# A change to a kernel

A Trainium2 kernel in Tile. Each change is traced through the code before it is run; then its result is given, and at the end why.

## The inputs

From the reference program:

~~~python
kernel_name = 'mk_xattn_ffn_d2_seqx_r8_ca89b7'
~~~

The reference program's inputs, by name, type and shape:

~~~text
x: float32 [64, 128, 128]
fside_BxSxS_0: float32 [64, 128, 128]
ctx_1024: float32 [64, 120, 128]
L0_xattn_Wq: float32 [128, 128]
L0_xattn_bq: float32 [128]
L0_xattn_Wk: float32 [128, 128]
L0_xattn_bk: float32 [128]
L0_xattn_Wv: float32 [128, 128]
L0_xattn_bv: float32 [128]
L0_xattn_Wp: float32 [128, 128]
L0_xattn_bp: float32 [128]
L0_ffn_wqkv: float32 [24, 128]
L0_ffn_w1: float32 [8, 704, 128]
L0_ffn_w2: float32 [8, 128, 352]
L1_xattn_W_q: float32 [128, 128]
L1_xattn_b_q: float32 [128]
L1_xattn_W_k: float32 [128, 128]
L1_xattn_b_k: float32 [128]
L1_xattn_W_v: float32 [128, 128]
L1_xattn_b_v: float32 [128]
L1_xattn_W_o: float32 [128, 128]
L1_xattn_b_o: float32 [128]
L1_ffn_Wg: float32 [8, 128]
L1_ffn_bg: float32 [8]
L1_ffn_W1: float32 [8, 64, 128]
L1_ffn_W2: float32 [8, 128, 64]
~~~

## The kernel

This version passes the check below. Parts that the changes do not touch are left out, as marked.

~~~python
from contextlib import ExitStack
import concourse.bass as bass
import concourse.tile as tile
from concourse import mybir
from concourse.masks import make_identity
from concourse._compat import with_exitstack
F32 = mybir.dt.float32
I32 = mybir.dt.int32
AF = mybir.ActivationFunctionType
ALU = mybir.AluOpType
AX = mybir.AxisListType
PSUM = bass.MemoryType.PSUM
ET = mybir.EngineType
ORDERED = {ET.PE, ET.Activation, ET.DVE, ET.Pool}
B = 64
GB = 4
NG = B // GB
S = 128
D = 128
H = 16
HD = 8
NV = 2
NS = 4
KF = 128
KC = 120
E = 8
ROW = D + E
F = 352
NF = 3
TT = 256
CAP = B * S + TT
NTL = (2 * B * S + E * (TT - 1)) // TT
GA = 10
NA = (2 * GA * GB * S - E * (TT - 1)) // TT
R = 64
EPS = 1e-5
SCALE = HD ** -0.5
BIG = 3.0e38
@with_exitstack
def transformer_kernel(ctx, tc, a, out):
    nc = tc.nc
    const = ctx.enter_context(tc.tile_pool(name="const", bufs=1))
    resid = ctx.enter_context(tc.tile_pool(name="resid", bufs=1))
    xg = []
    for g in range(NG):
        t = resid.tile([S, GB, D], F32, name=f"x_{g}", tag=f"x_{g}")
        xg.append(t)
    def load_x(g):
        nc.sync.dma_start(
            xg[g], a["x"][g * GB : (g + 1) * GB].rearrange("b p d -> p b d")
        )
    for g in range(4):
        load_x(g)
    ident = const.tile([128, 128], F32, name="ident")
    make_identity(nc, ident)
    power = const.tile([128, 1], F32, name="power")
    nc.vector.memset(power, -0.5)
    def load_const(name, shape, src):
        t = const.tile(shape, F32, name=f"c_{name}", tag=f"c_{name}")
        nc.sync.dma_start(t, src)
        return t
    def load_row(name, n):
        return load_const(name, [128, n], a[name].partition_broadcast(128))
    def attention_weights(p):
        return dict(
            wq=load_const(p + "wq", [D, NV, 128], a[p + "wq"]),
            wk=load_const(p + "wk", [D, NV, 128], a[p + "wk"]),
            wv=load_const(p + "wv", [D, D], a[p + "wv"]),
            wo=load_const(p + "wo", [D, D], a[p + "wo"]),
            bq=load_const(p + "bq", [128, NS], a[p + "bq"]),
            bk=load_const(p + "bk", [128, NV], a[p + "bk"]),
            bv=load_row(p + "bv", D),
            bo=load_row(p + "bo", D),
        )
    hmask = load_const("hmask", [128, 2], a["hmask"])
    l0 = attention_weights("a0_")
    stat = ctx.enter_context(tc.tile_pool(name="stat", bufs=4))
    rows = ctx.enter_context(tc.tile_pool(name="rows", bufs=2))
    class Norm:
        def __init__(self, n):
            self.mv = const.tile([S, B, 2], F32, name=f"mv_{n}", tag=f"mv_{n}")
            self.rstd = const.tile([S, B], F32, name=f"rstd_{n}", tag=f"rstd_{n}")
            self.n = n
            self.halves = {}
        def stats(self, b):
            if self.n < 2:
                if b % GB == 0:
                    self.halves[b // GB] = stat.tile(
                        [S, GB, 6], F32, name=f"st{self.n}", tag=f"st{self.n}", bufs=3
                    )
                nc.vector.bn_stats(self.halves[b // GB][:, b % GB, :], xg[b // GB][:, b % GB, :])
                return
            st = stat.tile([S, 6], F32, name="st", tag="st")
            nc.vector.bn_stats(st, xg[b // GB][:, b % GB, :])
            nc.vector.bn_aggr(self.mv[:, b, :], st)
        def put_together(self, g):
            st = self.halves[g]
            part = slice(g * GB, g * GB + GB)
            m, r = self.mv[:, part, 0], self.rstd[:, part]
            d = stat.tile([S, 2, GB], F32, name="d", tag="d")
# ... lines 101 to 110 left out
        def roots(self, b0, b1):
            if self.n < 2:
                for g in range(b0 // GB, b1 // GB):
                    self.put_together(g)
                return
            r = self.rstd[:, b0:b1]
            nc.gpsimd.tensor_scalar(r, self.mv[:, b0:b1, 1], EPS, 1.0, ALU.add, ALU.mult)
            nc.gpsimd.tensor_tensor(r, r, power.to_broadcast([S, b1 - b0]), ALU.pow)
            nc.gpsimd.tensor_scalar(
                self.mv[:, b0:b1, 0], self.mv[:, b0:b1, 0], -1.0, 1.0, ALU.mult, ALU.mult
            )
        def normed(self, g, pool=rows, bufs=1, width=D, xn=None, js=range(GB)):
            if xn is None:
                xn = pool.tile([S, GB, width], F32, name="xn", tag="xn", bufs=bufs)
            for j in js:
                b = g * GB + j
                nc.gpsimd.tensor_scalar(
                    xn[:, j, :D], xg[g][:, j, :], self.mv[:, b, 0:1], self.rstd[:, b : b + 1],
                    ALU.add, ALU.mult,
                )
            return xn
        def turned(self, made, pt, dst):
            for j in range(GB):
                nc.tensor.transpose(pt[:, j * S : (j + 1) * S], made[:, j, :D], ident)
            nc.scalar.copy(dst, pt)
    norms = [Norm(n) for n in range(4)]
    keep = ctx.enter_context(tc.tile_pool(name="keep", bufs=1))
    K2, VS, NM = [], [], []
    for s in range(2):
        k = keep.tile([128, NV, GB, KF + KC], F32, name=f"k2_{s}", tag=f"k2_{s}")
        K2.append(k)
        v = keep.tile([KF, GB, H // 2, 2, 32], F32, name=f"v_{s}", tag=f"v_{s}")
# ... lines 143 to 146 left out
        m = keep.tile([S, 2, 128], F32, name=f"nm_{s}", tag=f"nm_{s}")
        nc.gpsimd.memset(m, 0.0)
        NM.append(m)
    def keys_of(w, src, g, v, n0, pk):
        nc.tensor.matmul(
            pk[:, : GB * n0], lhsT=w["wk"][:, v, :],
            rhs=src.rearrange("d b k -> d (b k)"), start=True, stop=True,
        )
        nc.scalar.activation(
            K2[g % 2][:, v, :, 0:n0], pk[:, : GB * n0].rearrange("p (b k) -> p b k", b=GB),
            AF.Identity, bias=w["bk"][:, v : v + 1],
        )
# ... lines 159 to 172 left out
    def attention(layer, w, norm, first, aside):
        chunks = [(0, KF), (KF, KC)] if first else [(0, KC)]
        nc_ = len(chunks)
        nk = sum(n for _, n in chunks)
        n0 = chunks[0][1]
        with ExitStack() as es:
            work = es.enter_context(tc.tile_pool(name=f"work{layer}", bufs=2))
            banks = es.enter_context(tc.tile_pool(name=f"banks{layer}", bufs=8, space=PSUM))
            k2 = [t[:, :, :, :nk] for t in K2]
            vs = [[cv[0][:n0]] for cv in VS]
            if first:
                for s in range(2):
                    v = work.tile([128, GB, H // 2, 2, 32], F32, name="vc", tag="vc")
                    vs[s].append(v[:KC])
            nm = NM
            src, q4s, xnTs, ps_, pavs, pts, ots, normed = {}, {}, {}, {}, {}, {}, {}, {}
            def loads(g):
                n = KF if first else KC
                t = work.tile([D, GB, n], F32, name="kvT", tag="kvT")
                nc.sync.dma_start(t, a["fsideT" if first else "ctxT"][:, g * GB : (g + 1) * GB, :])
                src[g] = t
            def context(g):
                if first:
                    s = g % 2
                    for v in range(NV):
                        nc.sync.dma_start(
                            k2[s][:, v, :, KF:], a["ctx_k"][:, v, g * GB : (g + 1) * GB, :]
                        )
                    nc.sync.dma_start(
                        vs[s][1].rearrange("k b h i w -> k b (h i w)"),
                        a["ctx_v"][:, g * GB : (g + 1) * GB, :],
                    )
            def mtile():
                return banks.tile([128, 512], F32, name="bank", tag="bank")
            def prep_x(g):
                xnT = work.tile([D, GB * S], F32, name="xnT", tag="xnT", bufs=1)
                norm.turned(normed.pop(g), mtile(), xnT)
                xnTs[g] = xnT
                q4s[g] = work.tile([128, GB, NS, S], F32, name="q4", tag="q4", bufs=3)
            def prep_q(g, v):
                pq = mtile()
                nc.tensor.matmul(pq, lhsT=w["wq"][:, v, :], rhs=xnTs[g], start=True, stop=True)
                for i in range(2):
                    s = 2 * v + i
                    nc.scalar.activation(
                        q4s[g][:, :, s, :], pq.rearrange("p (b q) -> p b q", b=GB),
                        AF.Identity, bias=w["bq"][:, s : s + 1], scale=hmask[:, i : i + 1],
                    )
            def prep_k(g, v):
                keys_of(w, src[g], g, v, n0, mtile())
            def prep_v(g):
                values_of(w, src[g], g, n0, mtile())
            def prep_batch(j):
                if j == 0:
                    xnT = work.tile([D, GB * S], F32, name="xnT", tag="xnT", bufs=1)
                    xnTs[0] = xnT
                    q4s[0] = work.tile([128, GB, NS, S], F32, name="q4", tag="q4", bufs=3)
                made = aside.normed(j)
                cols = slice(j * S, (j + 1) * S)
                pt = mtile()
                nc.tensor.transpose(pt[:, :S], made[:, j, :D], ident)
                nc.scalar.copy(xnTs[0][:, cols], pt[:, :S])
                pq = mtile()
                for v in range(NV):
                    nc.tensor.matmul(
                        pq[:, v * S : (v + 1) * S], lhsT=w["wq"][:, v, :], rhs=xnTs[0][:, cols],
                        start=True, stop=True,
                    )
                for v in range(NV):
                    for i in range(2):
                        t = 2 * v + i
                        nc.scalar.activation(
                            q4s[0][:, j, t, :], pq[:, v * S : (v + 1) * S],
                            AF.Identity, bias=w["bq"][:, t : t + 1], scale=hmask[:, i : i + 1],
                        )
            def prep(it, half):
                g, j = it // GB + 1, it % GB
                if not first:
                    if g == 1:
                        if (j, half) == (2, 1):
                            prep_v(1)
                        elif j == 1:
                            prep_k(1, half)
                    elif g < NG:
                        pieces = (
                            (), (lambda: prep_k(g, 0), lambda: prep_k(g, 1)),
                            (lambda: prep_v(g), lambda: prep_x(g)),
                            (lambda: prep_q(g, 0), lambda: prep_q(g, 1)),
                        )[j]
                        if half < len(pieces):
                            pieces[half]()
                    return
                if it == half == 0:
                    norm_of(1)
                    prep_x(1)
                if (j, half) == (3, 1):
                    if g + 1 < NG:
                        prep_x(g + 1)
                elif g >= NG:
                    return
                elif half == 0 and j < 2:
                    prep_q(g, j)
                elif (j, half) == (1, 1):
                    prep_k(g, 0)
                elif (j, half) == (2, 1):
                    prep_v(g)
                elif (j, half) == (3, 0):
                    prep_k(g, 1)
            def max_bank(b, ra, v):
                g, j = divmod(b, GB)
                r = slice(32 * ra, 32 * ra + 32)
                slots = range(2 * v, 2 * v + 2) if first else range(NS)
                pa = mtile()[:, : len(slots) * nk].rearrange("q (s k) -> q s k", k=nk)
                def mm(u, s):
                    nc.tensor.matmul(
                        pa[:, u, :], lhsT=q4s[g][r, j, s, :], rhs=k2[g % 2][r, s // 2, j, :],
                        start=True, stop=True,
                    )
                half = len(slots) // 2
                parts = [
                    lambda p=p: [mm(u, s) for u, s in enumerate(slots) if u // half == p]
                    for p in range(2)
                ]
                def reduce():
                    nc.vector.tensor_reduce(
                        nm[b % 2][:, :, 32 * ra + 16 + v : 32 * ra + 18].rearrange("q i v -> q v i")[
                            :, : len(slots) // 2
                        ],
                        pa.rearrange("q (v i) k -> q v i k", i=2), AX.X, ALU.max, negate=True,
                    )
                return parts, reduce
            def score_bank(b, ra, c):
                g, j = divmod(b, GB)
                k0, n = chunks[c]
                r = slice(32 * ra, 32 * ra + 32)
                pb = mtile()
                def mm(v):
                    nc.tensor.matmul(
                        pb[:n, v * 256 : (v + 1) * 256],
                        lhsT=k2[g % 2][r, v, j, k0 : k0 + n],
                        rhs=q4s[g][r, j, 2 * v : 2 * v + 2, :].rearrange("p s q -> p (s q)"),
                        start=True, stop=True,
                    )
                def exp():
                    nc.scalar.activation(ps_[b][:n, c, ra, :], pb[:n], AF.Exp, scale=SCALE)
                return [lambda: mm(0), lambda: mm(1)], exp
            def round_(ba, bc, rnd):
                one, two = ((0, 2), (1, 3)) if rnd % 2 == 0 else ((1, 3), (0, 2))
                left = [max_bank(ba, ra, rnd // 2) for ra in one] if ba is not None else []
                right = [score_bank(bc, ra, rnd // 2) for ra in two] if bc is not None else []
                banks = [x for pair in zip(left, right) for x in pair] if left and right else left + right
                for u in range(2):
                    for parts, _ in banks:
                        parts[u]()
                for _, after_ in banks:
                    after_()
            def shift(b):
                g, j = divmod(b, GB)
                pm = mtile()[:, : 2 * S]
                for i in range(2):
                    nc.tensor.transpose(pm[:, i * S : (i + 1) * S], nm[b % 2][:, i, :], ident)
                q = q4s[g][:, j, :, :].rearrange("p (v i) q -> p v (i q)", i=2)
                nc.vector.tensor_tensor(
                    q, q, pm.unsqueeze(1).to_broadcast([128, NV, 2 * S]), ALU.add
                )
            def values(b, v):
                g, j = divmod(b, GB)
                if v == 0:
                    pavs[b] = mtile()
                pav = pavs[b]
                p = ps_[b]
                for i in range(2):
                    for c, (_, n) in enumerate(chunks):
                        for ra in range(4):
                            nc.tensor.matmul(
                                pav[32 * ra : 32 * ra + 32, v * S : (v + 1) * S],
                                lhsT=vs[g % 2][c][:, j, 4 * v + ra, i, :],
                                rhs=p[:n, c, ra, (2 * v + i) * S : (2 * v + i + 1) * S],
                                start=(i == 0 and c == 0), stop=(i == 1 and c == nc_ - 1),
                            )
            def out1(b):
                ov = rows.tile([128, NV * S], F32, name="ov", tag="ov")
                nc.scalar.copy(ov, pavs.pop(b)[:, : NV * S])
                ots[b] = ov
            def out2(b):
                ov = ots.pop(b)
                pt = mtile()
                for v in range(NV):
                    nc.tensor.transpose(pt[:, v * 128 : (v + 1) * 128], ov[:, v * S : (v + 1) * S], ident)
                pt = pt[:, : NV * 128].rearrange("q (h w) -> q h w", w=16)
                rs = stat.tile([S, H], F32, name="rs", tag="rs")
                nc.vector.reciprocal(rs, pt[:, :, HD])
                o = rows.tile([S, H, HD], F32, name="o", tag="o")
                nc.vector.tensor_tensor(
                    o, pt[:, :, 0:HD], rs.unsqueeze(2).to_broadcast([S, H, HD]), ALU.mult
                )
                pts[b] = o
            def out3(b):
                pt = mtile()
                nc.tensor.transpose(pt[:, :S], pts.pop(b).rearrange("q h d -> q (h d)"), ident)
                oT = rows.tile([D, S], F32, name="oT", tag="oT")
                nc.scalar.copy(oT, pt[:, :S])
                oTs[b] = oT
            def out4(b):
                po = mtile()
                nc.tensor.matmul(po[:, :D], lhsT=oTs.pop(b), rhs=w["wo"], start=True, stop=True)
                pos_[b] = po
            def out5(b):
                xr = xg[b // GB][:, b % GB, :]
                nc.vector.tensor_tensor(xr, xr, pos_.pop(b)[:, :D], ALU.add)
                aside.made(b)
            def norm_of(g):
                if g < NG:
                    normed[g] = norm.normed(g)
                    nc.gpsimd.tensor_tensor(
                        xg[g], xg[g], w["bo"].unsqueeze(1).to_broadcast([S, GB, D]), ALU.add
                    )
            if first:
                loads(0)
                context(0)
                yield
                norm_of(0)
                prep_k(0, 0)
                prep_k(0, 1)
                prep_v(0)
                prep_x(0)
                prep_q(0, 0)
                prep_q(0, 1)
            else:
                prep_batch(0)
            loads(1)
            oTs, pos_ = {}, {}
            for it in range(B + (4 if first else 5)):
                def on(back, *steps):
                    b = it - back
                    if 0 <= b < B:
                        for f in steps:
                            f(b)
                def rounds(*which):
                    ba = it if it < B else None
                    bc = it - 2 if 0 <= it - 2 < B else None
                    for r in which:
                        if ba is not None or bc is not None:
                            round_(ba, bc, r)
                if first and it % GB == 2:
                    norm_of(it // GB + 2)
                if 2 <= it <= B + 1:
                    ps_[it - 2] = work.tile([128, nc_, 4, 512], F32, name="p", tag="p")
                on(3, lambda b: values(b, 0), lambda b: values(b, 1), out1)
                if it % GB == 0 and 0 < it // GB + 1 < NG:
                    if it:
                        loads(it // GB + 1)
                if it % GB == 2 and it // GB + 1 < NG:
                    context(it // GB + 1)
                rounds(0, 1)
                if first:
                    on(3, out2)
                    on(4, out4, out5)
                    on(1, shift)
                    aside.ahead(it)
                    prep(it, 0)
                    aside.call(it, mtile)
                    rounds(2, 3)
                    on(3, out3)
                    prep(it, 1)
                    aside.call(it, mtile)
                    aside.end(it, work, mtile)
                else:
                    if it < GB - 1:
                        prep_batch(it + 1)
                    prep(it, 0)
                    on(4, out3)
                    on(3, out2)
                    on(5, out4)
                    prep(it, 1)
                    on(1, shift)
                    on(5, out5)
                    aside.ahead(it)
                    if it == GB - 1 or it > GB and it % GB == 1:
                        norm_of(it // GB + 1)
                    if it == 1:
                        nc.gpsimd.tensor_tensor(
                            xg[0], xg[0], w["bo"].unsqueeze(1).to_broadcast([S, GB, D]), ALU.add
                        )
                    if it == GB - 1:
                        prep_x(1)
                        prep_q(1, 0)
                        prep_q(1, 1)
                    aside.fetch_for(it)
                    aside.call(it, mtile)
                    aside.call(it, mtile)
                ps_.pop(it - 3, None)
                yield
            aside.rest(mtile)
    QM = 2 * GB
    order = const.tile([128, E], F32, name="order")
    for e in range(E):
        nc.vector.memset(order[:, e : e + 1], float(E - e))
    class Router:
        def __init__(self, pool, layer, norm, nlog, wr, logits, chosen, xnT_of, parts, when=(7, 8)):
            self.rp = pool
            self.norm, self.nlog, self.wr = norm, nlog, wr
            self.when, self.layer = when, layer
            self.logits, self.chosen, self.xnT_of, self.parts = logits, chosen, xnT_of, parts
            self.lg, self.rows, self.mtile, self.t = {}, {}, None, -1
            self.done, self.last, self.probe = 0, [], None
            self.gens = [self.back(), self.front(), self.sent()]
            self.due = [0, 0, 0]
        def call(self, probe, mtile):
            self.mtile, self.probe = mtile, probe
            self.t += 1
            for k, gen in enumerate(self.gens):
                if self.due[k] <= self.t:
                    self.due[k] = next(gen, 1 << 30)
        def rest(self, mtile):
            self.mtile = mtile
            self.t = 1 << 20
            while min(self.due) < 1 << 30:
                self.call(None, mtile)
        def sent(self):
            while self.last or min(self.due[:2]) < 1 << 30:
                if self.last:
                    self.last.pop(0)(self.probe)
                yield self.t + (2 if self.t < 2 * B else 1)
        def front(self):
            for q, gs in enumerate(self.parts):
                for u, g in enumerate(gs):
                    made_at, at = self.when
                    yield 2 * (GB * g + made_at)
                    self.norm.roots(GB * g, GB * g + GB)
                    made = self.norm.normed(g, self.rp, 6, ROW)
                    yield 2 * (GB * g + at)
                    xnT = self.xnT_of(g)
                    self.norm.turned(made, self.mtile(), xnT)
                    yield 2 * (GB * g + at) + 1
                    if u == 0:
                        self.lg[q] = self.rp.tile([S, QM, 3 * E], F32, name="lg", tag="lg", bufs=2)[
                            :, :, : self.nlog
                        ]
                        self.rows[q] = []
                    self.rows[q].append(made)
                    pl = self.mtile()[:, : GB * self.nlog]
                    for j in range(GB):
                        nc.tensor.matmul(
                            pl[:, j * self.nlog : (j + 1) * self.nlog],
                            lhsT=xnT[:, j * S : (j + 1) * S], rhs=self.wr, start=True, stop=True,
                        )
                    nc.vector.tensor_copy(
                        self.lg[q][:, u * GB : u * GB + GB, :],
                        pl.rearrange("p (b l) -> p b l", b=GB),
                    )
                self.done = q + 1
        def back(self):
            for q, gs in enumerate(self.parts):
                while self.done <= q:
                    yield 0
                n = len(gs) * GB
                lg = self.lg.pop(q)[:, :n, :]
                l = []
                yield from self.logits(self, lg, n, l)
                yield from self.best(l[0], n, l)
                yield from self.chosen(self, gs[0] * GB, n, self.rows.pop(q), *l[1:])
        def tl(self, name, n, w=E):
            return self.rp.tile([S, QM, w], F32, name=name, tag=name)[:, :n, :]
        def best(self, lg, n, l):
            tl = self.tl
            def wide(x):
                return x.to_broadcast([S, n, E])
            order_b = order.unsqueeze(1).to_broadcast([S, n, E])
            def first_at(l, m, name):
                eq = tl("eq", n)
                nc.vector.tensor_tensor(eq, l, wide(m), ALU.is_equal)
                nc.vector.tensor_tensor(eq, eq, order_b, ALU.mult)
                at = tl("at", n, 1)
                nc.vector.tensor_reduce(at, eq, AX.X, ALU.max)
                one = tl(name, n)
                nc.vector.tensor_tensor(one, order_b, wide(at), ALU.is_equal)
                return one
            m1, m2 = tl("m1", n, 1), tl("m2", n, 1)
            nc.vector.tensor_reduce(m1, lg, AX.X, ALU.max)
            yield 0
            one1 = first_at(lg, m1, "one1")
# ... lines 555 to 557 left out
            rest = tl("rest", n)
            nc.vector.tensor_tensor(rest, lg, cap, ALU.min)
            nc.vector.tensor_reduce(m2, rest, AX.X, ALU.max)
            yield 0
# ... lines 562 to 568 left out
        def shares(self, e2, n, of=1.0):
            s1, s2 = self.tl("s1", n, 1), self.tl("s2", n, 1)
            nc.vector.tensor_scalar(s1, e2, 1.0 / of, 1.0 / of, ALU.mult, ALU.add)
            nc.vector.reciprocal(s1, s1)
            nc.vector.tensor_tensor(s2, e2, s1, ALU.mult)
            return s1, s2
    def logits0(rt, mix, n, l):
# ... lines 576 to 579 left out
        p = rt.rp.tile([S, QM, E, E], F32, name="pp", tag="pp")[:, :n]
# ... lines 581 to 596 left out
    def logits1(rt, lg, n, l):
        nc.vector.tensor_tensor(lg, lg, bg.unsqueeze(1).to_broadcast([S, n, E]), ALU.add)
        l.append(lg)
        yield 0
    hbm = ctx.enter_context(tc.tile_pool(name="hbm", bufs=1, space=bass.MemoryType.DRAM))
    xs = hbm.tile([E * CAP, ROW], F32, name="xs", tag="xs")
    ys = hbm.tile([NTL * TT, D], F32, name="ys", tag="ys")
    place = ctx.enter_context(tc.tile_pool(name="place", bufs=1))
    at = place.tile([S, B, 2], I32, name="at", tag="at")
    posns = place.tile([S, 2, B], F32, name="posns", tag="posns")
    chosen = place.tile([S, 2, B, E], F32, name="chosen", tag="chosen")
    spacer = place.tile([1, 1], F32, name="spacer", tag="spacer")
    zero = place.tile([S, 2, ROW], F32, name="zero", tag="zero")
# ... lines 610 to 615 left out
    AFTER = mybir.DependencyInfo(mybir.DependencyClass.Sync, mybir.DependencyReason.DATA)
    DEEP = 4
    scatters = []
    def behind(ins, earlier):
        for e in earlier:
            tc.add_manual_dep(ins.ins, e.ins.name, AFTER, reason="rows of one array")
    def scatter(probe, j, k, xn):
        if probe is None:
            nc.gpsimd.memset(spacer, 0.0)
        else:
            nc.gpsimd.tensor_copy(spacer, probe)
        s = nc.gpsimd.indirect_dma_start(
            xs, bass.IndirectOffsetOnAxis(at[:, j, k : k + 1], 0), xn, None
        )
        if scatters:
            tc.declare_no_dep(s.ins, group="scatters", reason="rows of their own")
        behind(s, [scatters[-DEEP] if len(scatters) >= DEEP else spare])
        tc.add_to_no_dep_group("scatters", s.ins)
        scatters.append(s)
    def dispatch(rt, q0, n, made, one1, one2, e2):
# ... lines 636 to 638 left out
        for k, (one, share) in enumerate(zip((one1, one2), rt.shares(e2, n))):
            nc.gpsimd.tensor_copy(chosen[:, k, q0 : q0 + n, :], one)
            nc.gpsimd.tensor_tensor(two[k], one, share.to_broadcast([S, n, E]), ALU.mult)
        for u, xn in enumerate(made):
# ... lines 643 to 651 left out
        counts = rt.rp.tile([S, 2, E, QM], F32, name="counts", tag="counts")[:, :, :, :n]
        nc.vector.tensor_copy(counts, pm.rearrange("p u q e -> p u e q"))
        yield 0
        sums = rt.rp.tile([S, 1 + E * QM], F32, name="sums", tag="sums")[:, : 1 + E * n]
        nc.vector.memset(sums[:, 0:1], 0.0)
        flat = rt.rp.tile([S, E * QM], F32, name="flat", tag="flat")[:, : E * n]
# ... lines 658 to 663 left out
        start = rt.rp.tile([S, E], F32, name="start", tag="start")
        nc.vector.tensor_tensor(start, filled[-1] if filled else first_row, low[:, :, 0], ALU.subtract)
        after = place.tile([S, E], F32, name=f"filled_{q0}", tag=f"filled_{q0}")
        nc.vector.tensor_tensor(after, start, high[:, :, n - 1], ALU.add)
        filled.append(after)
        yield 0
        row = rt.rp.tile([S, E, QM], F32, name="row", tag="row")[:, :, :n]
# ... lines 671 to 678 left out
        for j in range(n):
            rt.last.append(lambda probe, j=j: [scatter(probe, q0 + j, k, made[j // GB][:, j % GB, :]) for k in range(2)])
    lists_ = ctx.enter_context(tc.tile_pool(name="lists", bufs=1))
    back = place.tile([S, B, 2], I32, name="back", tag="back")
    def small(name, shape, dt=F32):
        return lists_.tile(shape, dt, name=name, tag=name)
    TILES = {}
    def value(ap, most):
        return nc.values_load(
            ap, engines=(ET.SP,), min_val=0, max_val=most,
            skip_runtime_bounds_check_because="it is clamped where it is made",
        )
    def tiles_before(top, name, more):
# ... lines 692 to 694 left out
        if not more:
            nc.vector.tensor_scalar(count, count, float(TT - 1), None, ALU.subtract)
        used = small("used", shape)
        nc.vector.tensor_tensor(
# ... lines 699 to 703 left out
    def summed(nt, name):
        begin = small(f"begin_{name}", [S, 1 + E])
        nc.vector.memset(begin[:, 0:1], 0.0)
        nc.vector.tensor_tensor_scan(begin[:, 1:], nt, zero[:, 0, :E], 0.0, ALU.add, ALU.add)
        return begin
    def tile_list(name, n, begin, off):
# ... lines 710 to 719 left out
        yield
        nc.vector.tensor_scalar(te, te, 1.0, None, ALU.subtract)
        nc.vector.tensor_tensor(ge, ge, off[0:1, :].unsqueeze(1).to_broadcast(shape), ALU.mult)
        yield
        nc.vector.tensor_reduce(tr, ge, AX.X, ALU.max)
        nc.vector.tensor_tensor(none, t, begin[0:1, E:].to_broadcast([1, n]), ALU.is_ge)
        nc.vector.tensor_scalar(none, none, float(E * CAP), None, ALU.mult)
        yield
        nc.vector.scalar_tensor_tensor(tr, t, float(TT), tr, ALU.mult, ALU.add)
        nc.vector.tensor_tensor(tr, tr, none, ALU.add)
        nc.vector.tensor_scalar(tr, tr, float(E * CAP - TT), None, ALU.min)
        yield
        te_i, tr_i = small(f"te_i_{name}", [1, n], I32), small(f"tr_i_{name}", [1, n], I32)
# ... lines 733 to 735 left out
        yield
    def lists():
        while len(filled) < GA // 2:
            yield
        nt = tiles_before(filled[GA // 2 - 1], "a", False)
        yield
        begin_a = summed(nt, "a")
        off = small("off_a", [S, E])
        nc.vector.scalar_tensor_tensor(off, begin_a[:, :E], -float(TT), first_row, ALU.mult, ALU.add)
        yield
        yield from tile_list("a", NA, begin_a, off)
        while len(filled) < NG // 2:
            yield
        top = filled[-1]
        nt = tiles_before(top, "b", True)
        yield
        in_a, cut = small("in_a", [S, E]), small("cut", [S, 1 + E])
        nc.vector.tensor_scalar(cut, begin_a, float(NA), None, ALU.min)
        nc.vector.tensor_tensor(in_a, cut[:, 1:], cut[:, :E], ALU.subtract)
        nc.vector.tensor_tensor(nt, nt, in_a, ALU.subtract)
        begin_b = summed(nt, "b")
        yield
        off, two = small("off_b", [S, E]), small("two", [S, E])
        nc.vector.tensor_tensor(two, in_a, begin_b[:, :E], ALU.subtract)
        nc.vector.scalar_tensor_tensor(off, two, float(TT), first_row, ALU.mult, ALU.add)
        top_i = small("top_i", [1, E], I32)
        nc.vector.tensor_copy(top_i, top[0:1, :])
        TILES["top"] = top_i
        yield
        yield from tile_list("b", NTL - NA, begin_b, off)
        first, more, move = small("first", [S, E]), small("more", [S, E]), small("move", [S, E])
        nc.vector.scalar_tensor_tensor(first, in_a, float(TT), first_row, ALU.mult, ALU.add)
        nc.vector.scalar_tensor_tensor(move, begin_a[:, :E], float(TT), first_row, ALU.mult, ALU.subtract)
        nc.vector.tensor_tensor(more, two, begin_a[:, :E], ALU.add)
        nc.vector.tensor_scalar(more, more, float(NA), -float(TT), ALU.subtract, ALU.mult)
        for k in range(2):
            got = []
            for n, col in enumerate((first, move, more)):
                yield
                prod, by = small("prod", [S, B, E]), small(f"by_{n}", [S, B])
                nc.vector.tensor_tensor(
                    prod, chosen[:, k], col.unsqueeze(1).to_broadcast([S, B, E]), ALU.mult
                )
                yield
                nc.vector.tensor_reduce(by, prod, AX.X, ALU.add)
                got.append(by)
            yield
            at_, move_, more_ = got
            nc.vector.tensor_tensor(at_, posns[:, k], at_, ALU.is_ge)
            nc.vector.tensor_tensor(more_, more_, at_, ALU.mult)
            nc.vector.tensor_tensor(move_, move_, more_, ALU.add)
            nc.vector.tensor_tensor(back[:, :, k], move_, posns[:, k], ALU.add)
    SLOTS = 5
    def tile_stage(work, mtile):
        w_of, x_of, xT_of, hT_of, share_of, y_of = {}, {}, {}, {}, {}, {}
        probes = [None]
        zeros_left = list(range(E))
        def slot(t):
            if t % SLOTS < 3:
                s = work.tile([128, GB, NS, S], F32, name="q4", tag="q4", bufs=3)
                return s.rearrange("p b s q -> p (b s q)")
            s = work.tile([128, GB, H // 2, 2, 32], F32, name="vc", tag="vc")
            return s.rearrange("p b h i w -> p (b h i w)")
        def fetch(t):
            name, u = ("a", t) if t < NA else ("b", t - NA)
            te_i, tr_i = TILES[name]
            e = value(te_i[:, u : u + 1], E - 1)
# ... lines 803 to 821 left out
                    )
            w_of[t], x_of[t], share_of[t], y_of[t] = w, x, share, y
        def zeros(e):
            r = value(TILES["top"][:, e : e + 1], E * CAP - TT)
            z = nc.sync.dma_start(xs[bass.ds(r, TT)].rearrange("(h p) d -> p h d", p=S), zero)
            tc.declare_no_dep(z.ins, group="scatters", reason="rows of no token")
            tc.add_to_no_dep_group("scatters", z.ins)
        def turn(t):
            x = x_of.pop(t)
            pt = mtile()[:, :TT]
            for h in range(2):
                nc.tensor.transpose(pt[:, h * S : (h + 1) * S], x[:, h, :], ident)
            nc.scalar.copy(xT_of[t], pt)
        def hidden(t):
            w, xT = w_of[t], xT_of.pop(t)
            p = work.tile([128, 2, 4, 512], F32, name="p", tag="p").rearrange("p c a n -> p (c a n)")
            hT = p[:, : NF * TT].rearrange("p (c t) -> p c t", c=NF)
            for c in range(NF):
                ph = mtile().rearrange("p (u t) -> p u t", u=2)
                for u in range(2):
                    nc.tensor.matmul(
                        ph[:, u, :], lhsT=w[:, c, u * 128 : (u + 1) * 128], rhs=xT, start=True, stop=True
                    )
                sa = p[:, (NF + c) * TT : (NF + c + 1) * TT]
                nc.scalar.activation(sa, ph[:, 0, :], AF.Silu)
                nc.vector.tensor_tensor(hT[:, c, :], sa, ph[:, 1, :], ALU.mult)
            hT_of[t] = hT
        def project(t):
            w, hT = w_of.pop(t), hT_of.pop(t)
            po = mtile()[:, : 2 * D].rearrange("p (h d) -> p h d", h=2)
            for h in range(2):
                for c in range(NF):
                    nc.tensor.matmul(
                        po[:, h, :], lhsT=hT[:, c, h * S : (h + 1) * S], rhs=w[:, c, 256:],
                        start=(c == 0), stop=(c == NF - 1),
                    )
            y, share = y_of.pop(t), share_of.pop(t)
            for h in range(2):
                nc.vector.tensor_scalar(y[:, h, :], po[:, h, :], share[:, h, :], None, ALU.mult)
            nc.sync.dma_start(ys[t * TT : (t + 1) * TT].rearrange("(h p) d -> p h d", p=S), y)
            probes.append(y[0:1, 0, 0:1])
        def between(t):
            rt = aside0.router
            if min(rt.due) < 1 << 30:
                for _ in range(2):
                    rt.call(probes[-1], mtile)
            elif zeros_left and "top" in TILES:
                zeros(zeros_left.pop(0))
            next(aside0.steps, None)
            if t == NA:
                kvT = work.tile([D, GB, KF], F32, name="kvT", tag="kvT")
                kvT = kvT.rearrange("d b k -> d (b k)")[:, : GB * KC]
                kvT = kvT.rearrange("d (b k) -> d b k", b=GB)
                nc.sync.dma_start(kvT, a["ctxT"][:, 0:GB, :])
                probes[0] = kvT
            for v in range(NV):
                if t == NA + 6 + 2 * v:
                    keys_of(l1, probes[0], 0, v, KC, mtile())
            if t == NA + 10:
                values_of(l1, probes[0], 0, KC, mtile())
        for t in range(2):
            fetch(t)
            yield
        yield
        fetch(2)
        turn(0)
        for t in range(NTL):
            if t + 1 < NTL:
                turn(t + 1)
            hidden(t)
            if t:
                project(t - 1)
            if t + 3 < NTL:
                if t + 3 == NA:
                    assert len(filled) == NG // 2 and not zeros_left
                    for _ in aside0.steps:
                        pass
                fetch(t + 3)
            if t > 2:
                between(t)
            yield
        project(NTL - 1)
    LAG = 4
    class Ahead:
        def ahead(self, it):
            for b in range(*((4, 8), (8, 12), (12, 13), (13, 14))[it] if it < 4 else (it + 10, it + 11)):
                if b < B:
                    self.lead(b)
    class Aside0(Ahead):
        def __init__(self):
            parts = [(2 * k, 2 * k + 1) for k in range(NG // 2)]
            self.steps = lists()
            self.router = Router(rp, 0, norms[1], 3 * E, wr0, logits0, dispatch, self.xnT_of, parts)
        def xnT_of(self, g):
            return self.router.rp.tile([D, GB * S], F32, name="xnT", tag="xnT", bufs=1)
        def lead(self, b):
            norms[0].stats(b)
            if b % GB == GB - 1:
                norms[0].roots(b + 1 - GB, b + 1)
        def made(self, b):
            norms[1].stats(b)
        def call(self, it, mtile):
            b = min(it - LAG, B - 1)
            probe = None if b < 0 else norms[1].halves[b // GB][0:1, b % GB, 1:2]
            self.router.call(probe, mtile)
            next(self.steps, None)
        def end(self, it, work, mtile):
            if it == B - 2:
                self.tiles = tile_stage(work, mtile)
            if it >= B - 2:
                next(self.tiles)
        def rest(self, mtile):
            for _ in self.tiles:
                pass
    wr0 = load_const("wqkvT", [D, 3 * E], a["wqkvT"])
    upper = load_const("upper", [128, 128], a["upper"])
    ones = load_const("ones", [128, 128], a["ones"])
    first_row = load_row("first_row", E)
    rp = ctx.enter_context(tc.tile_pool(name="route", bufs=1))
    aside0 = Aside0()
    steps = attention(0, l0, norms[0], True, aside0)
    next(steps)
    for b in range(GB):
        aside0.lead(b)
    next(steps)
    for g in range(4, NG):
        load_x(g)
    l1 = attention_weights("a1_")
    wr1 = load_const("wgT", [D, E], a["wgT"])
    bg = load_row("bg", E)
    lw1 = load_const("lw1T", [D, E * R], a["lw1T"])
    steps256 = load_row("steps256", CAP // TT)
    tiles = load_const("tiles", [1, NTL], a["tiles"])
    select = load_const("select", [128, 4, 128], a["select"])
    lw2 = load_const("lw2T", [128, 4, D], a["lw2T"].rearrange("(c p) d -> p c d", p=128))
    with tc.manual_schedule(engines=ORDERED):
        for _ in range(B - 2):
            next(steps)
    with tc.manual_schedule(engines=ORDERED | {ET.SP}):
        for _ in steps:
            pass
    class Aside1:
        def __init__(self, pool):
            self.pool, self.got, self.b, self.xn = pool, {}, 0, None
            self.xnTs, self.gates, self.ready = {}, [], []
            for k in range(2):
                t = pool.tile([S, QM, 32], F32, name=f"gates_{k}", tag=f"gates_{k}")
                nc.gpsimd.memset(t, 0.0)
                self.gates.append(t)
            parts = [(2 * k, 2 * k + 1) for k in range(GA // 2)] + [(g,) for g in range(GA, NG)]
            self.router = Router(
                rp, 1, norms[3], E, wr1, logits1, self.weigh, self.xnT_of, parts, (8, 9)
            )
            self.work = self.experts()
        def fetch(self, n):
            for b in range(self.b, min(self.b + n, B)):
                if b % 2 == 0:
                    self.got[b // 2] = self.pool.tile([S, 2, 2, D], F32, name="yb", tag="yb", bufs=5)
                y = self.got[b // 2]
                for k in range(2):
                    nc.gpsimd.indirect_dma_start(
                        y[:, k, b % 2, :], None, ys,
                        bass.IndirectOffsetOnAxis(back[:, b, k : k + 1], 0),
                    )
            self.b = min(self.b + n, B)
        def lead(self, b):
            if b % 2 == 0:
                j, y = b % GB, self.got.pop(b // 2)
                x = xg[b // GB][:, j : j + 2, :]
                for k in range(2):
                    nc.gpsimd.tensor_tensor(x, x, y[:, k], ALU.add)
            norms[2].stats(b)
            if b < GB:
                if b % 2:
                    norms[2].roots(b - 1, b + 1)
                    self.xn = norms[2].normed(0, xn=self.xn, js=(b % GB - 1, b % GB))
            elif b % GB == GB - 1:
                norms[2].roots(b + 1 - GB, b + 1)
        def normed(self, j):
            return self.xn
        def made(self, b):
            norms[3].stats(b)
        def ahead(self, it):
            for b in ((2, 3), (), (4, 5), (6, 7), (8, 9), (10, 11))[it] if it < 6 else (it + 6,):
                if b < B:
                    self.lead(b)
        def fetch_for(self, it):
            self.fetch(2 if it < 5 else 1)
        def xnT_of(self, g):
            self.xnTs[g] = self.pool.tile([D, GB * S], F32, name="xnT", tag="xnT", bufs=4)
            return self.xnTs[g]
        def weigh(self, rt, q0, n, made, one1, one2, e2):
            t = self.gates[0]
            self.gates.reverse()
            for one, s in zip((one1, one2), rt.shares(e2, n, 2.0)):
                nc.vector.tensor_tensor(one, one, s.to_broadcast([S, n, E]), ALU.mult)
            nc.vector.tensor_tensor(t[:, :n, :E], one1, one2, ALU.add)
            for u in range(n // GB):
                self.ready.append((q0 // GB + u, t[:, u * GB : u * GB + GB, :]))
            yield 0
        def experts(self):
            for g in range(NG):
# ... lines 1024 to 1029 left out
                gT = self.pool.tile([128, S], F32, name="gT", tag="gT", bufs=1)
                nc.scalar.copy(gT, pt)
                xnT = self.xnTs.pop(g)
                hT = self.pool.tile([128, 4, GB * S], F32, name="h1", tag="h1", bufs=1)
# ... lines 1034 to 1051 left out
                for j0 in range(0, GB, 2):
# ... lines 1053 to 1065 left out
                    yield
        def call(self, it, mtile):
            self.mtile = mtile
            self.router.call(None, mtile)
            self.half = not getattr(self, "half", True)
            if self.half:
                next(self.work, None)
        def rest(self, mtile):
            self.mtile = mtile
            while next(self.work, self) is not self:
                for _ in range(3):
                    self.router.call(None, mtile)
    with ExitStack() as es:
        aside1 = Aside1(es.enter_context(tc.tile_pool(name="yb", bufs=1)))
# ... lines 1080 to 1083 left out
        with tc.manual_schedule(engines=ORDERED):
            for _ in attention(1, l1, norms[2], False, aside1):
                pass
def _laid_out(inp):
    import numpy as np
    A = {k: np.asarray(v) for k, v in inp.items()}
    def padded_w(w):
        p = np.zeros((w.shape[0], NV, 4, 32), np.float32)
        p[..., : 2 * HD] = w.reshape(-1, NV, 4, 2 * HD)
        return p.reshape(-1, NV, 128)
    def slots_b(b):
        p = np.zeros((4, 32, NV, 2), np.float32)
        for i in range(2):
            p[:, i * HD : (i + 1) * HD, :, i] = b.reshape(NV, 4, 2, HD)[:, :, i].transpose(1, 2, 0)
        return p.reshape(128, NS)
    def keys_b(b):
        p = padded_w(b.reshape(1, D)).reshape(NV, 4, 32).copy()
        for v in range(NV):
            p[v, :, 2 * HD + v] = 1.0
        return p.reshape(NV, 128).T
# ... lines 1104 to 1155 left out
def kernel(**inputs):
# ... lines 1157 to 1160 left out
    for name, v in _laid_out(inputs).items():
        arrays[f"in_{name}"] = v
        args[name] = nc.dram_tensor(
            f"in_{name}", v.shape, mybir.dt.from_np(v.dtype), kind="ExternalInput"
        ).ap()
    out = nc.dram_tensor("out_x", (B, S, D), F32, kind="ExternalOutput").ap()
# ... lines 1167 to 1171 left out
~~~

## The check

Each version is built for the chip and then run in the instruction-level simulator with its race detector on. The run must end, and the outputs must be finite and agree with the reference within bounds. A version can fail by a data race, a semaphore race, a deadlock, NaN or inf, wrong values, a read of memory that it has not written, or a refusal by the build. The simulator fills memory that was never written with NaN and refuses most reads of bytes that still belong to an earlier tile. Tile gives a tile its slot at its first write; tiles of one tag take their slots in the order in which the code first writes them, while other ready work may be reordered; a deadlock over slots is found when the kernel is built. The race detector takes semaphore waits and drains, with what follows from them, as order. Queue order serves between TensorE's matmuls and transposes, except in the row-tile case below; on another engine it does not order a compute instruction's write after an earlier compute instruction's read, whatever the distance. It also counts as data races, when nothing orders them, two engines on one PSUM bank and 32-partition quadrant, reads included; two matmuls from different row tiles of one tiling mode into one bank and quadrant; and two Pool instructions in which different Q7 cores both read or both write the same 16 partitions, the cores being counted from each operand's start partition. A wait on an engine's compute instruction covers its earlier compute instructions. Most reads of SBUF or PSUM bytes last written under another tensor's name are refused, padding included.

## Change 1, to the kernel above

~~~diff
--- before.py
+++ after.py
@@ -262,7 +262,7 @@
                         if half < len(pieces):
                             pieces[half]()
                     return
-                if it == half == 0:
+                if (it, half) == (0, 1):
                     norm_of(1)
                     prep_x(1)
                 if (j, half) == (3, 1):
@@ -270,8 +270,11 @@
                         prep_x(g + 1)
                 elif g >= NG:
                     return
-                elif half == 0 and j < 2:
+                elif half == 0 and j < 2 and it:
                     prep_q(g, j)
+                elif (it, half) == (1, 1):
+                    prep_q(g, 0)
+                    prep_k(g, 0)
                 elif (j, half) == (1, 1):
                     prep_k(g, 0)
                 elif (j, half) == (2, 1):
@@ -361,6 +364,7 @@
                     nc.tensor.transpose(pt[:, v * 128 : (v + 1) * 128], ov[:, v * S : (v + 1) * S], ident)
                 pt = pt[:, : NV * 128].rearrange("q (h w) -> q h w", w=16)
                 rs = stat.tile([S, H], F32, name="rs", tag="rs")
+                aside.probe = rs[0:1, 0:1]
                 nc.vector.reciprocal(rs, pt[:, :, HD])
                 o = rows.tile([S, H, HD], F32, name="o", tag="o")
                 nc.vector.tensor_tensor(
@@ -427,13 +431,13 @@
                 rounds(0, 1)
                 if first:
                     on(3, out2)
+                    prep(it, 0)
+                    rounds(2, 3)
+                    on(1, shift)
+                    on(3, out3)
+                    aside.call(it, mtile)
                     on(4, out4, out5)
-                    on(1, shift)
                     aside.ahead(it)
-                    prep(it, 0)
-                    aside.call(it, mtile)
-                    rounds(2, 3)
-                    on(3, out3)
                     prep(it, 1)
                     aside.call(it, mtile)
                     aside.end(it, work, mtile)
@@ -469,7 +473,7 @@
     for e in range(E):
         nc.vector.memset(order[:, e : e + 1], float(E - e))
     class Router:
-        def __init__(self, pool, layer, norm, nlog, wr, logits, chosen, xnT_of, parts, when=(7, 8)):
+        def __init__(self, pool, layer, norm, nlog, wr, logits, chosen, xnT_of, parts, when=(7.5, 8)):
             self.rp = pool
             self.norm, self.nlog, self.wr = norm, nlog, wr
             self.when, self.layer = when, layer
@@ -901,7 +905,6 @@
                 between(t)
             yield
         project(NTL - 1)
-    LAG = 4
     class Ahead:
         def ahead(self, it):
             for b in range(*((4, 8), (8, 12), (12, 13), (13, 14))[it] if it < 4 else (it + 10, it + 11)):
@@ -910,7 +913,7 @@
     class Aside0(Ahead):
         def __init__(self):
             parts = [(2 * k, 2 * k + 1) for k in range(NG // 2)]
-            self.steps = lists()
+            self.steps, self.probe = lists(), None
             self.router = Router(rp, 0, norms[1], 3 * E, wr0, logits0, dispatch, self.xnT_of, parts)
         def xnT_of(self, g):
             return self.router.rp.tile([D, GB * S], F32, name="xnT", tag="xnT", bufs=1)
@@ -921,9 +924,7 @@
         def made(self, b):
             norms[1].stats(b)
         def call(self, it, mtile):
-            b = min(it - LAG, B - 1)
-            probe = None if b < 0 else norms[1].halves[b // GB][0:1, b % GB, 1:2]
-            self.router.call(probe, mtile)
+            self.router.call(self.probe, mtile)
             next(self.steps, None)
         def end(self, it, work, mtile):
             if it == B - 2:
~~~

### Trace

**1. Hunks, in order.**
- `prep`, first test: `norm_of(1)` and `prep_x(1)` move from (it 0, half 0) to (0, 1). Touches rows `xn` (bufs 1), work `xnT` (bufs 1), `q4` (bufs 3), `xg[1]`.
- `prep`, branches: `prep_q(g, j)` now needs `it` nonzero; (1, 1) calls `prep_q(g, 0)` and `prep_k(g, 0)`.
- `out2`: `aside.probe = rs[0:1, 0:1]`. Tag `rs`, pool `stat`, bufs 4.
- Main loop, `first` branch: new order is out2, prep half 0, rounds(2, 3), shift, out3, call, out4, out5, ahead, prep half 1, call. Touches banks (bufs 8), `oT` (bufs 2), `nm`, `q4`.
- Router default `when` becomes (7.5, 8).
- `LAG` removed; `Aside0` gains `self.probe = None`, and `call` passes it on.

**2. Does group 1 normalise before its statistics exist?** `ahead(0)` runs `lead` for 4 to 7, with `roots(4, 8)` at b = 7. It now follows prep(0, 0) and precedes prep(0, 1). `norm_of(1)` sits in the latter, so `mv` and `rstd` of group 1 are traced first. The statistics also precede the `bo` addition to `xg[1]`, as they must. Later groups: `norm_of(2)` at it 2 follows `ahead(1)` (8 to 11); `norm_of(3)` at it 6 follows lead(15) at it 5; the last, `norm_of(15)` at it 54, needs lead(63), made at it 53. Closed.

**3. Is every query and key piece of group 1 still produced, and only after its input?**
- prep(0, 0): j = 0, but `it` is 0, so nothing runs.
- prep(0, 1): `xnTs[1]` and `q4s[1]` are made; no later branch matches.
- prep(1, 0): `prep_q(1, 1)`.
- prep(1, 1): the new branch, `prep_q(1, 0)` and `prep_k(1, 0)`. It shadows the old (1, 1) branch but contains that work.
- prep(2, 1): `prep_v(1)`; prep(3, 0): `prep_k(1, 1)`; prep(3, 1): `prep_x(2)`.

All are traced before `max_bank(4, ...)` at it 4. For it 4, prep_q(2, 0); for it 5, prep_q(2, 1) and prep_k(2, 0): the old path. At it 60 to 63, g = 16 and nothing is made. The four slots s of `q4s[1]` are all written, merely v = 1 before v = 0.

**4. Do the single-buffered tiles still turn over?** Rows `xn`: `norm_of(0)` with `prep_x(0)` before the loop, `norm_of(1)` and `prep_x(1)` together at it 0, `norm_of(2)` at it 2 and `prep_x(2)` at it 3. One holder at a time. `xnT`: group 0's last reader is the pre-loop `prep_q(0, 1)`; group 1's is `prep_q(1, 0)` at it 1; group 2's write is at it 3. `q4` has three slots: group 3 first writes at it 8, and group 0's last score is b = 3 at it 5. No new write waits on a later reader.

**5. Can moved rounds or shift see half-made maxima?** At it, rounds write `nm[it % 2]`, while `shift(it - 1)` reads `nm[(it - 1) % 2]`, complete after rounds(2, 3) of the previous trip. That side is rewritten at it + 1, after the shift. The scores at it use batch it - 2, shifted in trip it - 1. Trip 1: shift(0). Trip 2: score of batch 0, already shifted. Trip 64: shift(63), score 62; trip 65: score 63. The max of batch `it` reads its own j of `q4`, unshifted until trip it + 1. Values and order hold.

**6. Are keys overwritten under a reader?** prep half 0 writes `prep_k(g, 1)` at it = 4g - 1, whereas group g - 2, sharing `K2[g % 2]`, has its last score at 4g - 3. `prep_k(g, 0)` runs at 4g - 3, half 1, which still follows rounds(2, 3) of that trip. The move leaves both orders intact.

**7. `oT` has two slots and out3 now precedes out4. Does it starve?** Trip 4: out3(1) writes `oT` for batch 1 while `oT` for batch 0 awaits out4(0) later in the trip. Two live tiles, two slots. Trip 5: out3(2) needs batch 0's slot, whose reader out4(0) was traced in trip 4. The last, trip 67, does only out4(63). With the ordered engines following the code, the slot's reader always comes earlier, so there is no cycle. `o` and `ov` keep their order.

**8. Banks.** A round holds four tiles; shift, out3 and out4/out5 each take one and finish with it at once. `pos_` and `pavs` do not span the moved calls. `pm` in dispatch is read by `counts` before its yield; the lines that fill it are left out, but they did not change. Eight slots are enough. Tile gives live tiles separate banks and makes the waits between engines on a bank; the moved instructions pass through the same tracking.

**9. Does the router run before out5 has fed it?** Calls have t = 2·it and 2·it + 1. Group g's last batch, 4g + 3, reaches out5 at it = 4g + 7, which is now between the two calls. The old time 2·(4g + 7) would fall ahead of it. The new one, 2·(4g + 7.5) = 8g + 15, is the second call, after out5. Group 0: t = 15, it 7. Group 15: t = 135, it 67, the last call of the loop. The float compares with integers without trouble. The next yields are 8g + 16 and 8g + 17, unchanged, so `done`, the lists and `filled` advance on the same calls as before, as does the assertion at t + 3 == NA. Layer 1 passes its own (8, 9).

**10. Who writes the probe's bytes before they are read?** `aside.probe` is set one line before `nc.vector.reciprocal(rs, ...)` writes all [S, H]; both calls follow out2 in that trip. Before trip 3 the probe is None, a case for which `scatter` has the memset branch. At trip 67 the probe is batch 63's `rs`, still the newest of four. While out2 runs, each trip replaces it, so its last reader lies three trips ahead of the slot's reuse at b + 4. Shapes are [1, 1] to [1, 1]; Pool reads SBUF, which the Trainium skill allows, and both operands start at partition 0. Tile derives the DVE-to-Pool wait and the release after the Pool read. DVE's later reciprocal waits on a Pool copy that stands earlier in code: no ring.

**11. Removed reads.** The old probe read `halves` of `st1`; `put_together` still does, and three slots suffice with group g's read at the end of trip 4g + 7, before made(4g + 8). `LAG` has no other printed use. In layer 1, setting `probe` on `Aside1` is plain Python and is never used. `tile_stage` uses its own `probes`.

**12. Weighing.** Every dependency displaced by the reorder has its compensating edit: half 1 for group 1, 7.5 for the router, a second `oT` slot. The riskiest new access is Pool's read of `rs`, closed by `nc.vector.reciprocal(rs, pt[:, :, HD])` being traced ahead of every call, with bufs 4. The forecast is a pass, with some doubt left for slots in the unprinted router lines.

Verdict before the run: it passes the check (chance of passing: 90 in 100).

### Result

The version passed the check. It also gave the right result on a Trainium2 chip.

## Why change 1 passed

A near version read memory that it had not written, or went out of bounds:

~~~text
RuntimeError: Attempt to read data for sbuf tensor st1_745 (id: 105) accessed memory that's partially uninitialized
~~~

From that version to this one:

~~~diff
--- before.py
+++ after.py
@@ -474,5 +474,5 @@
         nc.vector.memset(order[:, e : e + 1], float(E - e))
     class Router:
-        def __init__(self, pool, layer, norm, nlog, wr, logits, chosen, xnT_of, parts, when=(7, 8)):
+        def __init__(self, pool, layer, norm, nlog, wr, logits, chosen, xnT_of, parts, when=(7.5, 8)):
             self.rp = pool
             self.norm, self.nlog, self.wr = norm, nlog, wr
~~~

The place most easily broken is the router's read of `st1`. The change puts `on(4, out4, out5)` between the two `aside.call` lines of the `first` branch. `out5` runs `aside.made(b)`, which writes column `b % GB` of `halves`. Group g's last column is batch 4g + 3, written in trip 4g + 7 after that trip's first call (t = 8g + 14) and before its second (t = 8g + 15).

`front` yields `2 * (GB * g + made_at)` and then calls `roots`, which runs `put_together`, whose printed line takes `st = self.halves[g]`. With 7 the read comes at 8g + 14, when one of the four columns is still unwritten. With 7.5 it comes at 8g + 15, after `bn_stats` has written it.

The near version differs only in `when=(7, 8)`, and its message names `st1_745` as "partially uninitialized", which fits the missing column. The group is not named; group 0 at t = 14 is likely. The passing kernel used 7 safely because `out5` stood before both calls. The rule comes from code order and the message: Tile orders accesses as traced and cannot supply a write traced later.

The trace in hindsight. Step 9 decided it: it placed `out5` between the calls and recounted 8g + 15, with t = 15 for group 0 and t = 135 for group 15. Step 12 instead ranked the read of `rs` as riskiest; the near version's run points to `st1`.

False in step 10: "its last reader lies three trips ahead of the slot's reuse at b + 4". Batch b's `rs` is last read in trip b + 3 and reused by batch b + 4 in trip b + 7, four trips on. The conclusion is unaffected. Also false, in step 12: "a second `oT` slot" is not an edit of this change; `rows` already had `bufs=2`, and no hunk touches it. The two slots suffice all the same, as step 7 shows.

Step 8 touched left-out dispatch lines and step 11 the partly left-out `put_together`. The pass settles the doubt about slots in the unprinted router lines, and the chip run gave the right result.

To carry over. When a producer is moved between two calls of a generator scheduled by a step counter, recompute which call first follows the last write for the first and last group, and check that the consumer's due time is no earlier.
